# A change to a kernel

A Trainium2 kernel in raw Bass. Each change is traced through the code before it is run; then its result is given, and at the end why.

## The inputs

From the reference program:

~~~python
kernel_name = 'mk_gnn_resnorm_d1_gnn_r8_4d5555'
~~~

The reference program's inputs, by name, type and shape:

~~~text
x: float32 [12500, 128]
src: int32 [200000]
dst: int32 [200000]
edge_type_9: int32 [200000]
L0_gnn_W_msg: float32 [128, 128]
L0_gnn_b_msg: float32 [128]
L0_gnn_edge_embed: float32 [9, 128]
L0_gnn_W_ih: float32 [384, 128]
L0_gnn_W_hh: float32 [384, 128]
L0_gnn_b_ih: float32 [384]
L0_gnn_b_hh: float32 [384]
~~~

## The kernel

This version passes the check below. Parts that the changes do not touch are left out, as marked.

~~~python
import math
import concourse.bass as bass
from concourse import mybir
from contextlib import ExitStack
N, H, E, NT = 12500, 128, 200000, 9
P = 128
G = 4
TILES = 1564
T0 = 428
NG = TILES - T0
GROUPS = NG // G
EP = TILES * P
W = 96
D = 15
NB = 3
DB = D // NB
HI = 98
TAIL = N - (HI - 1) * P
BC = DB * HI
RING = 34
KB = 3
# ... lines 22 to 24 left out
BN = 256
LOW0 = 3 * BN
CB0 = 5
DCAP = BN * CB0
R = 16 * BN
NBLK = (N + BN - 1) // BN
ACC = N + 100
DUMP = N
# ... lines 33 to 42 stand in the diff
BF16 = mybir.dt.bfloat16
F16 = mybir.dt.float16
I32 = mybir.dt.int32
U16 = mybir.dt.uint16
ALU = mybir.AluOpType
ACT = mybir.ActivationFunctionType
AX = mybir.AxisListType.X
# ... lines 50 to 55 stand in the diff
        best = 1
        for k in (2, 3, 4, 5, 6, 8, 12, 16):
            r = (t + k) * P
            per_node = E * E / (2.0 * N * r)
            if place(r) - place(t * P) + 5.5 * math.sqrt(P * k) / per_node + 1 <= D - 1:
                best = k
        best = min(best, T0 - t)
        out.append((t, best))
        t += best
    while len(out) % 4:
# ... lines 66 to 69 left out
DG = dense_groups()
QUADS = len(DG) // 4
# ... lines 72 to 79 left out
STAGES = ("hh", "ms", "ih", "rz", "t2", "th", "yt", "turn", "bn", "sd", "ln")
SLOTS = (("hh", "ms"), ("ih", "rz"), ("t2", "th", "zero"), ("yt",), ("turn",), ("bn", "sd"), ("ln",))
def dense_units():
    units = []
    for q in range(QUADS + 1):
        for s in range(4):
            if q < QUADS:
                t, k = DG[4 * q + s]
                units += [(0.75, ("B", 4 * q + s, e)) for e in range(t, t + k)]
            if q:
                units.append((2.2, ("F", q - 1, s)))
        if q:
            units.append((0.0, ("A", q - 1)))
    return units
# ... lines 94 to 153 stand in the diff
        def sb(name, shape, dt=F32):
            return ctx.enter_context(nc.sbuf_tensor(name, shape, dt))
        def pb(name, shape):
            return ctx.enter_context(nc.psum_tensor(name, shape, F32))
        def sem(name):
            return ctx.enter_context(nc.semaphore(name))
        mem = sb("mem", [P, XS + 2 * (R + W) + 2 * DW])
        xs = mem[:, 0:XS].bitcast(BF16).rearrange("p (c h f) -> p c h f", c=3, h=HI)
        ring = mem[:, XS:XS + 2 * (R + W)].rearrange("p (a n) -> p a n", a=2)
        den = mem[:, XS + 2 * (R + W):XS + 2 * (R + W) + 2 * DW].rearrange("p (a n) -> p a n", a=2)
        whole = mem[:, 0:2 * ACC].rearrange("p (a n) -> p a n", a=2)
# ... lines 165 to 171 stand in the diff
        hiI = bbuf[:, 4664:4664 + T0].bitcast(I32)
        loI = bbuf[:, 5092:5092 + T0].bitcast(I32)
        idx = sb("idx", [P, TILES], I32)
        rel = sb("rel", [P, GROUPS, G], F16)
        key = sb("key", [P, T0], F16)
        lo = sb("lo", [P, T0], F16)
        dre = sb("dre", [P, T0], F16)
        typ = sb("typ", [P, TILES], F16)
        gbI = sb("gbI", [1, GROUPS], I32)
        dbI = sb("dbI", [1, len(DG)], I32)
        chk = bbuf[0:1, 5520:5520 + GROUPS]
        vi = sb("vi", [1, 8])
        flag = sb("flag", [1, 1], I32)
        dbase = sb("dbase", [P, len(DG)])
        dmax = sb("dmax", [1, len(DG)])
        iota = sb("iota", [P, D * HI], F16)
# ... lines 188 to 201 stand in the diff
        md = sb("md", [P, 2, 4])
        cb = sb("cb", [NT, 2, 4 * D])
        wm = sb("wm", [P, H])
        em = sb("em", [NT, H])
        bmb = sb("bmb", [NT, H])
        wih = sb("wih", [P, 3 * H])
        whh = sb("whh", [P, 3 * H])
        bi = sb("bi", [P, 3])
        bh = sb("bh", [P, 3])
        bs = sb("bs", [P, 2])
# ... lines 212 to 222 stand in the diff
        dI = mem[:, 0:512].bitcast(I32).rearrange("p (j e) -> p j e", j=4)
        st = sb("st", [P, 2, 6])
        mv = sb("mv", [P, 2, 2])
        rs = sb("rs", [P, 2])
        sd = sb("sd", [P, 2])
        g_d = nc.dram_tensor("g_scratch", (2 * GP,), F32, kind="Internal").ap()
        d_d = nc.dram_tensor("d_scratch", (2 * DP,), F32, kind="Internal").ap()
        psb = pb("psb", [P, NB, 512])
        psf = pb("psf", [P, 512])
        psg = pb("psg", [P, 512])
# ... lines 233 to 247 stand in the diff
        def read_flag(engine):
            return nc.values_load(flag[0:1, 0:1], engines=[engine], min_val=0, max_val=4 * GP,
                                  skip_runtime_bounds_check_because="a count of violated conditions")
        def store(sp, i):
            n0, n, q = size(ORDER[i])
            sp.wait_ge(S["s_ln"], i + 1)
            sp.dma_start(out[n0:n0 + n, :].rearrange("(p s) h -> p (s h)", s=2),
                         yo[0:q, i % 2, :, :].rearrange("p s h -> p (s h)")).then_inc(s_o[i % 2], 16)
        block = ctx.enter_context(nc.Block())
        @block.sync
        def _(sp):
# ... lines 259 to 265 stand in the diff
            sp.dma_start(gm.rearrange("p a g -> p (a g)"), g_d.partition_broadcast(P)).then_inc(S["s_bg"], 16)
            sp.wait_ge(S["s_md"], 1)
            sp.dma_start(d_d.rearrange("(a p j) -> p a j", a=2, j=4), md[:, :, :]).then_inc(S["s_sd2"], 16)
            sp.wait_ge(S["s_sd2"], 16)
            sp.dma_start(dm.rearrange("p a g -> p (a g)"), d_d.partition_broadcast(P)).then_inc(S["s_bd2"], 16)
            sp.wait_ge(S["s_fl"], 1)
# ... lines 272 to 284 stand in the diff
                    sp.wait_ge(S["s_y"], i - 1)
                sp.dma_start(xb[:, i % 2, 0:n], xT[:, n0:n0 + n]).then_inc(s_x[i % 2], 16)
                if i >= 2:
                    store(sp, i - 2)
            for i in range(NBLK - 2, NBLK):
                store(sp, i)
            for j in range(2):
                sp.wait_ge(s_o[j], 16 * len(ORDER[j::2]))
        @block.gpsimd
        def _(pool):
# ... lines 295 to 303 left out
            def gather(p):
                if p >= RING:
                    pool.wait_ge(S["s_used"], p - RING + 1)
# ... lines 307 to 309 left out
                ).then_inc(s_g[p % RING], 16)
# ... lines 311 to 318 left out
        def _(v):
            cnt = [0]
            def link(ins):
                cnt[0] += 1
                ins.then_inc(S["s_d"], 1)
                v.wait_ge(S["s_d"], cnt[0])
            def more(ins):
                cnt[0] += 1
                ins.then_inc(S["s_d"], 1)
# ... lines 328 to 335 left out
            more(v.memset(vi[:, :], 0.0))
            v.wait_ge(S["s_tl"], 16)
            more(v.tensor_copy(typ[:, :], typI))
            v.wait_ge(S["s_dt"], 16)
# ... lines 340 to 354 stand in the diff
            link(v.tensor_tensor(chk, lbF[:, 1, :], g0, ALU.is_lt))
            link(v.tensor_reduce(vi[:, 2:3], chk, AX, ALU.add))
            for _ in range(2):
                link(v.tensor_scalar(chk, g0, float(LOW0 + R), float(R), ALU.is_ge, ALU.mult))
                link(v.tensor_tensor(g0, g0, chk, ALU.subtract))
            more(v.tensor_scalar(gbI[:, :], g0, float(LOW0), None, ALU.subtract))
            v.wait_ge(S["s_bd2"], 16)
            v.wait_ge(S["s_idx"], 16)
            for j, t, k, n in runs():
                more(v.tensor_reduce(dbase[:, j:j + n],
# ... lines 365 to 382 left out
            link(v.tensor_tensor(chk[:, 0:nd], dmax[:, :], dbase[0:1, :], ALU.subtract))
            link(v.tensor_scalar(chk[:, 0:nd], chk[:, 0:nd], float(D), None, ALU.is_ge))
            link(v.tensor_reduce(vi[:, 4:5], chk[:, 0:nd], AX, ALU.add))
            link(v.tensor_reduce(chk[:, 0:1], vi[:, :], AX, ALU.add))
            v.tensor_copy(flag[:, :], chk[:, 0:1]).then_inc(S["s_fl"], 1)
            v.wait_ge(S["s_w"], 16 * 7)
            more(v.tensor_tensor(em[:, :], em[:, :], bmb[:, :], ALU.add))
            link(v.tensor_tensor(bs[:, :], bi[:, 0:2], bh[:, 0:2], ALU.add))
            v.wait_ge(S["s_io"], 2)
            v.wait_ge(S["s_fl"], 1)
# ... lines 393 to 401 stand in the diff
                    v.wait_ge(S["s_pg"], i + 1)
                    link(v.scalar_tensor_tensor(out=t[:, 0, :], in0=pB[:, 0:n], scalar=bh[:, 2:3],
                                                in1=r[:, 0, :], op0=ALU.add, op1=ALU.mult))
                    v.tensor_tensor(t[:, 1, :], t[:, 0, :], pB[:, BN:BN + n], ALU.add).then_inc(S["s_t2"], 1)
                elif kind == "yt":
                    v.wait_ge(S["s_n"], i + 1)
                    more(v.tensor_tensor(t[:, 0, :], xx, t[:, 2, :], ALU.subtract))
                    more(v.tensor_tensor(t[:, 1, :], xx, t[:, 2, :], ALU.add))
                    v.wait_ge(S["s_d"], cnt[0] - 1)
                    link(v.tensor_tensor(t[:, 0, :], t[:, 0, :], r[:, 1, :], ALU.mult))
                    v.wait_ge(S["s_pg"], i + 1)
                    v.tensor_tensor(yT[:, 0:n], t[:, 0, :], t[:, 1, :], ALU.add).then_inc(S["s_y"], 1)
                elif kind == "bn":
                    v.wait_ge(S["s_pt"], i + 1)
                    for s in range(2):
                        more(v.bn_stats(st[0:q, s, :], pC[0:q, BN + s * H:BN + (s + 1) * H]))
                    for s in range(2):
                        v.wait_ge(S["s_d"], cnt[0] - 1 + s)
                        ins = v.bn_aggr(mv[0:q, s, :], st[0:q, s, :])
                    ins.then_inc(S["s_mv"], 1)
                elif kind == "ln":
                    v.wait_ge(S["s_sd"], i + 1)
                    if i >= 2:
                        v.wait_ge(s_o[i % 2], 16 * (i // 2))
                    link(v.reciprocal(rs[0:q, :], sd[0:q, :]))
                    for s in range(2):
                        ins = v.tensor_scalar(yo[0:q, i % 2, s, :], pC[0:q, BN + s * H:BN + (s + 1) * H],
                                              mv[0:q, s, 0:1], rs[0:q, s:s + 1], ALU.subtract, ALU.mult)
                    ins.then_inc(S["s_ln"], 1)
                    v.wait_ge(S["s_ln"], i + 1)
                elif kind == "zero":
                    v.wait_ge(S["s_pm"], i + 1)
                    v.wait_ge(S["s_acc"], seen)
                    v.memset(ring[:, :, o:o + n], 0.0).then_inc(S["s_acc"], 1)
            linked = cnt[0]
            with v.If(bad == 0):
                settle()
                regs = {}
# ... lines 440 to 450 stand in the diff
                                        ALU.is_equal).then_inc(S["s_oh"], 1)
                    elif it[0] == "B":
                        _, j, e = it
# ... lines 454 to 462 stand in the diff
                def load_bases(table, at, k, hi):
                    _, vals = nc.values_load_multi_w_load_instructions(
                        table[0:1, at:at + k], engines=[ET.DVE], min_val=0, max_val=hi,
                        skip_runtime_bounds_check_because="the least destination of a group is a node")
                    return vals
                def consume(it):
                    seen = BEFORE[it]
                    if it[0] == "G":
                        g = it[1]
                        if g % 4 == 0:
                            for j, q in enumerate(load_bases(gbI, g, min(4, GROUPS - g), R - 1)):
                                regs[g + j] = q
# ... lines 475 to 491 stand in the diff
                        v.tensor_tensor(m, m, ring[:, :, 0:DCAP - LOW0], ALU.add).then_inc(S["s_acc"], 1)
                        v.wait_ge(S["s_acc"], seen + 1)
                        v.memset(ring[:, :, 0:DCAP - LOW0], 0.0).then_inc(S["s_acc"], 1)
                    elif it[0] == "wrap":
                        v.wait_ge(S["s_acc"], seen)
                        m = ring[:, :, 0:W]
                        v.tensor_tensor(m, m, ring[:, :, R:R + W], ALU.add).then_inc(S["s_acc"], 1)
                        v.wait_ge(S["s_acc"], seen + 1)
                        v.memset(ring[:, :, R:R + W], 0.0).then_inc(S["s_acc"], 1)
                    elif it[0] == "A":
                        q = it[1]
                        bases = load_bases(dbI, 4 * q, 4, DCAP - 1)
                        v.wait_ge(S["s_fd"], q + 1)
                        for s in range(4):
                            v.wait_ge(S["s_acc"], seen + max(0, 2 * s - 1))
                            d = den[:, 0, bass.ds(bases[s], D)]
                            v.tensor_tensor(d, d, psf[:, s * D:(s + 1) * D], ALU.add).then_inc(S["s_acc"], 1)
                            if s:
                                v.wait_ge(S["s_acc"], seen + 2 * s)
                            c = den[0:NT, 1, bass.ds(bases[s], D)]
                            v.tensor_tensor(c, c, cb[:, q % 2, s * D:(s + 1) * D], ALU.add).then_inc(S["s_acc"], 1)
# ... lines 513 to 519 stand in the diff
                            ahead.setdefault(own[a - back] if a >= back else ("G", 0), []).append(it)
                for it in ahead[None]:
                    prepare(it)
                for it in ITEMS:
                    consume(it)
                    for nxt in ahead.get(it, []):
                        prepare(nxt)
            with v.Else():
# ... lines 528 to 540 stand in the diff
                                               min_val=0, max_val=DUMP,
                                               skip_runtime_bounds_check_because="a destination is a node")
                            q = whole[:, :, bass.ds(d, 1)]
                            v.tensor_tensor(q, q, g2s[:, :, bass.ds(e, 1)], ALU.add)
                            v.drain()
                        v.drain().then_inc(S["s_sl"], 1)
                v.drain().then_inc(S["s_main"], 1)
                for i, b in enumerate(ORDER):
                    for s in STAGES:
                        final(s, i, b, True, 0)
        @block.tensor
        def _(pe):
            pe.wait_ge(S["s_fl"], 1)
            bad = read_flag(ET.PE)
# ... lines 555 to 560 stand in the diff
                    else:
                        pe.wait_ge(S["s_acc"], seen)
# ... lines 563 to 585 stand in the diff
                    pe.wait_ge(S["s_y"], i + 1)
                    yv = yT[:, 0:n].rearrange("f (p s) -> f s p", s=2)
                    for s in range(2):
                        ins = pe.transpose(pC[0:q, BN + s * H:BN + (s + 1) * H], yv[:, s, :], ident[:, :])
                    ins.then_inc(S["s_pt"], 1)
            with pe.If(bad == 0):
                pe.wait_ge(S["s_id"], 2)
# ... lines 593 to 610 stand in the diff
                        _, j, e = it
                        t_j, k_j = DG[j]
                        first, last = e == t_j, e == t_j + k_j - 1
                        pe.wait_ge(S["s_ok"], e + 1)
                        b = e % KB
                        for i in range(NB):
                            if j and first:
# ... lines 618 to 624 stand in the diff
                        if f == 0:
                            pe.wait_ge(S["s_eb"], 3 * (4 * q + 4))
                            if q == 0:
                                pe.wait_ge(S["s_xl"], XC)
                            else:
                                pe.wait_ge(S["s_acc"], BEFORE[("A", q - 1)] + 8)
                        for h in range(HI * f // PARTS, HI * (f + 1) // PARTS):
                            kk = P if h < HI - 1 else TAIL
                            for c in range(3):
                                ins = pe.matmul(psf[:, 0:4 * D], xs[0:kk, c, h, :], Bb[q % 2][0:kk, h, :],
                                                start=(h == 0 and c == 0), stop=(h == HI - 1 and c == 2),
                                                skip_group_check=True)
                        if f == PARTS - 1:
                            ins.then_inc(S["s_fd"], 1)
                    elif it[0] in STAGES:
# ... lines 640 to 651 stand in the diff
                    for s in STAGES:
                        final(s, i, b, True, 0)
        @block.scalar
        def _(act):
# ... lines 656 to 659 left out
            act.dma_start(bmb[:, :], bmsg.partition_broadcast(NT)).then_inc(S["s_w"], 16)
            act.dma_start(wih[:, :], wihT).then_inc(S["s_w"], 16)
            act.dma_start(whh[:, :], whhT).then_inc(S["s_w"], 16)
            act.dma_start(bi[:, :], bih).then_inc(S["s_w"], 16)
# ... lines 664 to 680 stand in the diff
                elif kind == "th":
                    act.wait_ge(S["s_t2"], i + 1)
                    act.activation(tn[:, 2, 0:n], tn[:, 1, 0:n], ACT.Tanh, bias=bi[:, 2:3]).then_inc(S["s_n"], 1)
                elif kind == "sd":
                    act.wait_ge(S["s_mv"], i + 1)
                    if i:
# ... lines 687 to 708 stand in the diff
                            q, s = j // 4, j % 4
                            act.wait_ge(S["s_kd"], e + 1)
                            if s == 0 and q >= 2:
                                act.wait_ge(S["s_fd"], q - 1)
                                act.wait_ge(S["s_acc"], BEFORE[("A", q - 2)] + 8)
                            if j == 4:
                                act.wait_ge(S["s_xb"], XC)
                            for i in range(NB):
                                o = s * D + i * DB
                                ins = act.copy(Bb[q % 2][:, :, o:o + DB].rearrange("p h d -> p d h"),
                                               psb[:, i, 0:BC].rearrange("p (d h) -> p d h", d=DB))
                                if i == 0:
# ... lines 721 to 731 stand in the diff
    import concourse.bacc as bacc
    from concourse.bass_utils import run_bass_kernel_spmd
    cut = T0 * P
    def lay(a):
        return np.ascontiguousarray(a)
    def turned(a, fill):
        a = np.asarray(a)
        return np.concatenate([a[cut:], np.full(EP - E, fill, a.dtype), a[:cut]])
    def by_tile(a, fill):
        return lay(turned(a, fill).reshape(TILES, P).T)
    def repeated(a, n):
        return np.concatenate([a, np.repeat(a[-1:], n - a.shape[0])])
    x, dst = np.asarray(x), np.asarray(dst)
    arrays = {
# ... lines 746 to 748 left out
        "dstT": by_tile(dst, -1),
        "dstG": repeated(dst[cut:], GP * G * P).reshape(P, 3, G * P),
# ... lines 751 to 757 stand in the diff
        "wihT": lay(np.asarray(L0_gnn_W_ih).T),
        "whhT": lay(np.asarray(L0_gnn_W_hh).T),
        "bih": lay(np.asarray(L0_gnn_b_ih).reshape(3, H).T),
        "bhh": lay(np.asarray(L0_gnn_b_hh).reshape(3, H).T),
    }
    nc = bacc.Bacc("TRN2", target_bir_lowering=False, num_devices=1)
    args = [nc.dram_tensor(f"in_{k}", a.shape, mybir.dt.from_np(a.dtype), kind="ExternalInput").ap()
            for k, a in arrays.items()]
    out = nc.dram_tensor("out_0", (N, H), F32, kind="ExternalOutput").ap()
# ... lines 767 to 769 left out
~~~

## The check

Each version is built for the chip and then run in the instruction-level simulator with its race detector on. The run must end, and the outputs must be finite and agree with the reference within bounds. A version can fail by a data race, a semaphore race, a deadlock, NaN or inf, wrong values, a read of memory that it has not written, or a refusal by the build. The simulator fills memory that was never written with NaN and refuses most reads of bytes that still belong to an earlier tile. The race detector takes semaphore waits and drains, with what follows from them, as order. Queue order serves between TensorE's matmuls and transposes, except in the row-tile case below; on another engine it does not order a compute instruction's write after an earlier compute instruction's read, whatever the distance. It also counts as data races, when nothing orders them, two engines on one PSUM bank and 32-partition quadrant, reads included; two matmuls from different row tiles of one tiling mode into one bank and quadrant; and two Pool instructions in which different Q7 cores both read or both write the same 16 partitions, the cores being counted from each operand's start partition. A wait on an engine's compute instruction covers its earlier compute instructions. Most reads of SBUF or PSUM bytes last written under another tensor's name are refused, padding included.

## Change 1, to the kernel above

~~~diff
--- before.py
+++ after.py
@@ -33,10 +33,13 @@
 EPS = 1e-5
 MARGIN = 130.0
 PARTS = 4
-XC = 7
+XC = 14
 XH = HI // XC
-LEAD = 2
-REST = 20
+LEAD = 5
+REST = 14
+AHEAD = 3
+STEPS = (2, 3)
+SHIFT = 3
 DW = DCAP + D + 1
 XS = 3 * HI * H // 2
 F32 = mybir.dt.float32
@@ -50,6 +53,10 @@
 ET = mybir.EngineType
 def place(rank):
     return N * (rank / E) ** 2
+def width(g):
+    r = min(E, T0 * P + 512 * (g + 1))
+    nodes = 512 * 2.0 * N * r / (E * E)
+    return min(W, 4 * math.ceil((nodes + 7.0 * math.sqrt(512.0) * nodes / 512 + 4) / 4))
 def dense_groups():
     out, t = [], 0
     while t < T0:
@@ -94,60 +101,87 @@
 def schedule():
     units = dense_units()
     total = sum(w for w, _ in units)
-    items, lb, ub, low, clear = [], [], [], LOW0, LOW0 + R
+    items, lb, ub, low, clear = [], [], [], LOW0, LOW0 + 4 * BN
     blocks = list(range(CB0, NBLK))
-    done, spent, busy, late = 0, 0.0, [], False
+    done, spent, active, late = 0, 0.0, [], None
+    def step(more):
+        nonlocal done, low, clear
+        out = []
+        for a in list(active):
+            slot = a.pop(0)
+            for it in slot:
+                if it[0] == "zero":
+                    clear = max(clear, BN * (it[2] + 1) + R)
+            out += slot
+            if not a:
+                active.remove(a)
+        if late is None:
+            free = not active
+        else:
+            free = len(active) < 2 and (not active or len(SLOTS) - len(active[-1]) >= SHIFT - 1)
+        if free and blocks:
+            b = blocks[0]
+            if b < CB0 or more:
+                blocks.pop(0)
+                slots = [[(s, done, b) for s in slot if s != "zero" or b >= CB0] for slot in SLOTS]
+                if b >= CB0:
+                    low = BN * (b + 1)
+                    if b == CB0:
+                        slots[0].insert(0, ("merge",))
+                    elif (BN * b - LOW0) % R == 0:
+                        slots[0].insert(0, ("wrap", b))
+                done += 1
+                active.append(slots)
+        return out
     for g in range(GROUPS):
         lb.append(float(low))
         ub.append(float(clear - W))
-        assert place(min(E, T0 * P + 512 * (g + 1))) + MARGIN < clear - W
+        top = place(min(E, T0 * P + 512 * (g + 1)))
+        assert top + MARGIN < clear - W
         chunks = [[("G", g)]]
-        if g < XC:
-            chunks.append([("X", g)])
+        if g == 0:
+            chunks.append([("dzero",)])
+        if 2 * g <= XC:
+            xi = [("X", c, k) for c, k in ((2 * g - 2, 1), (2 * g, 0), (2 * g - 1, 1), (2 * g + 1, 0))
+                  if 0 <= c < XC]
+            chunks += [[it] for it in xi]
+        if 4 <= 4 + g < R // BN:
+            chunks.append([("clear", 4 + g)])
+            clear = LOW0 + BN * (5 + g)
         while units and g >= LEAD and spent <= total * (g - LEAD) / (GROUPS - REST - LEAD):
             w, u = units.pop(0)
             spent += w
             chunks.append([u])
-        if not units and not late and low > DCAP:
-            late = True
+        if not units and late is None and low > DCAP:
+            late = done
             blocks = list(range(CB0)) + blocks
-        for c in range(2):
-            if not busy and blocks:
-                b = blocks[0]
-                if b < CB0 or place(min(E, T0 * P + 512 * (g + 1))) - MARGIN >= BN * (b + 1) or g == GROUPS - 1:
-                    blocks.pop(0)
-                    busy = [[(s, done, b) for s in slot if s != "zero" or b >= CB0] for slot in SLOTS]
-                    if b >= CB0:
-                        low = BN * (b + 1)
-                        if b == CB0:
-                            busy[0].insert(0, ("merge",))
-                        elif (BN * b - LOW0) % R == 0:
-                            busy[0].insert(0, ("wrap", b))
-                    done += 1
-            if busy:
-                slot = busy.pop(0)
-                for it in slot:
-                    if it[0] == "zero":
-                        clear = BN * (it[2] + 1) + R
-                chunks[0 if c == 0 else (len(chunks) + 1) // 2 if len(chunks) > 1 else -1].extend(slot)
+        n = STEPS[late is not None]
+        for c in range(n):
+            ready = blocks and (top - MARGIN >= BN * (blocks[0] + 1) or g == GROUPS - 1)
+            chunks[(len(chunks) * c) // n].extend(step(ready))
         for c in chunks:
             items += c
-    assert not units and late
-    for slot in busy:
-        items += slot
-    for b in blocks:
-        items += [(s, done, b) for s in STAGES]
-        done += 1
-    return items, lb, ub
-ITEMS, LB, UB = schedule()
+    assert not units and late is not None
+    while active or blocks:
+        items += step(True)
+    return items, lb, ub, late
+ITEMS, LB, UB, LATE = schedule()
+WG = [width(g) for g in range(GROUPS)]
 ORDER = [it[2] for it in ITEMS if it[0] == "hh"]
 def updates_before():
     n, out = 0, {}
     for it in ITEMS:
         out[it] = n
-        n += {"G": 1, "A": 8, "zero": 1, "merge": 2, "wrap": 2}.get(it[0], 0)
+        n += {"G": 1, "A": 8, "zero": 1, "clear": 1, "dzero": 1, "merge": 2, "wrap": 2}.get(it[0], 0)
     return out
 BEFORE = updates_before()
+def wing(i, slow):
+    return 0 if slow or i < LATE else (i - LATE + 1) % 2
+def before(i, slow):
+    j = i - 1
+    while j >= 0 and wing(j, slow) != wing(i, slow):
+        j -= 1
+    return j + 1
 def gnn_kernel(nc, x, xT, srcT, dstT, dstG, dstD, dstE, typT, low, wmT, bmsg, emb, wihT, whhT, bih, bhh, out):
     ctx = ExitStack()
     with ctx:
@@ -165,7 +199,7 @@
         bbufs = sb("bbufs", [P, 2, HI * 4 * D], F16)
         Bb = [bbufs[:, k, :].rearrange("p (h d) -> p h d", h=HI) for k in range(2)]
         bbuf = bbufs[:, :, :].rearrange("p a n -> p (a n)").bitcast(F32)
-        x1 = bbuf[:, HI * 2 * D:HI * 2 * D + XH * H].rearrange("p (h f) -> p h f", h=XH)
+        x1 = bbuf[:, HI * 2 * D:HI * 2 * D + 2 * XH * H].rearrange("p (c h f) -> p c h f", c=2, h=XH)
         gI = bbuf[:, 0:1536].bitcast(I32).rearrange("p (j e) -> p j e", j=3)
         dstI = bbuf[:, 1536:1536 + TILES].bitcast(I32)
         typI = bbuf[:, 3100:3100 + TILES].bitcast(I32)
@@ -188,14 +222,13 @@
         iotaF = sb("iotaF", [P, W])
         ident = sb("ident", [P, P])
         xg = sb("xg", [P, RING, H])
-        ohb = sb("ohb", [P, 2, G, W], BF16)
-        ohf = sb("ohf", [P, 2, G, W])
-        lbF = ohf[0:1, :, :, :].rearrange("p a g w -> p (a g w)")[:, 0:2 * GROUPS].rearrange("p (a g) -> p a g", a=2)
-        tohb = sb("tohb", [P, 2, G, NT], BF16)
+        ohs = sb("ohs", [P, AHEAD, G * W])
+        lbF = ohs[0:1, :, :].rearrange("p a w -> p (a w)")[:, 0:3 * GROUPS].rearrange("p (a g) -> p a g", a=3)
+        tohb = sb("tohb", [P, AHEAD, G, NT], BF16)
         ohk = sb("ohk", [P, KB, D * HI], BF16)
         ohl = sb("ohl", [P, KB, P], BF16)
-        ohd = sb("ohd", [P, KB, D], BF16)
-        tohd = sb("tohd", [P, KB, NT], BF16)
+        ohd = sb("ohd", [P, 2, 4, D], BF16)
+        tohd = sb("tohd", [P, 2, 4, NT], BF16)
         tohs = sb("tohs", [P, NT])
         spare = sb("spare", [P, 1])
         mm = sb("mm", [P, 2, 3])
@@ -212,11 +245,11 @@
         eps = sb("eps", [P, 1])
         xb = sb("xb", [P, 2, BN])
         arena = sb("arena", [P, 8 * BN])
-        x2 = arena[:, 0:XH * H].rearrange("p (h f) -> p h f", h=XH)
-        rz = arena[:, 0:2 * BN].rearrange("p (a n) -> p a n", a=2)
-        tn = arena[:, 2 * BN:5 * BN].rearrange("p (a n) -> p a n", a=3)
-        yT = arena[:, 5 * BN:6 * BN]
-        msg = yT
+        x2 = arena[:, 0:2 * XH * H].rearrange("p (c h f) -> p c h f", c=2, h=XH)
+        temps = [arena[:, 0:6 * BN], mem[:, 0:6 * BN]]
+        rzs = [a[:, 0:2 * BN].rearrange("p (a n) -> p a n", a=2) for a in temps]
+        tns = [a[:, 2 * BN:5 * BN].rearrange("p (a n) -> p a n", a=3) for a in temps]
+        yTs = [a[:, 5 * BN:6 * BN] for a in temps]
         yo = arena[:, 6 * BN:8 * BN].rearrange("p (a s h) -> p a s h", a=2, s=2)
         gm = arena[:, 0:2 * GP].rearrange("p (a g) -> p a g", a=2)
         dm = arena[:, 768:768 + 2 * DP].rearrange("p (a g) -> p a g", a=2)
@@ -233,15 +266,21 @@
         pA = pb("pA", [P, 512])
         pB = pb("pB", [P, 512])
         pC = pb("pC", [P, 512])
+        banks = [(pA[:, :], pB[:, :], pC[:, :]), (psb[:, 0, :], psb[:, 1, :], psb[:, 2, :])]
         g2 = psg[:, 0:2 * W].rearrange("p (a w) -> p a w", a=2)
         g2s = psg[:, 0:2 * P].rearrange("p (a w) -> p a w", a=2)
         names = ("s_idx s_gl s_dl s_dt s_tl s_lb s_w s_io s_id s_d s_mg s_md s_sg s_sd2 s_bg s_bd2 s_fl "
-                 "s_used s_oh s_of s_grp s_acc s_ok  s_kd s_bd s_eb s_fd s_toh s_tr s_sl s_main "
+                 "s_used s_oh s_grp s_acc s_ok  s_kd s_bd s_eb s_fd s_toh s_tr s_sl s_main "
                  "s_pm s_ms s_hh s_pg s_rz s_t2 s_n s_y s_pt s_mv s_sd s_ln s_xd s_xb s_xc s_xe s_xl").split()
         S = {n: sem(n) for n in names}
         s_g = [sem(f"s_g{i}") for i in range(RING)]
         s_x = [sem(f"s_x{i}") for i in range(2)]
         s_o = [sem(f"s_o{i}") for i in range(2)]
+        def onehots(g):
+            w = WG[g]
+            f = ohs[:, g % AHEAD, 0:G * w]
+            halves = f.bitcast(BF16).rearrange("p (g w k) -> p g w k", g=G, k=2)
+            return f.rearrange("p (g w) -> p g w", g=G), halves[:, :, :, 1]
         def size(b):
             n = min(BN, N - b * BN)
             return b * BN, n, n // 2
@@ -259,7 +298,7 @@
             sp.dma_start(gI[:, :, :], dstG).then_inc(S["s_gl"], 16)
             sp.dma_start(dstI, dstT).then_inc(S["s_dt"], 16)
             sp.dma_start(typI, typT).then_inc(S["s_tl"], 16)
-            sp.dma_start(lbF, low.rearrange("o (a g) -> o a g", a=2)).then_inc(S["s_lb"], 16)
+            sp.dma_start(lbF, low.rearrange("o (a g) -> o a g", a=3)).then_inc(S["s_lb"], 16)
             sp.wait_ge(S["s_mg"], 1)
             sp.dma_start(g_d.rearrange("(a p j) -> p a j", a=2, j=3), mm[:, :, :]).then_inc(S["s_sg"], 16)
             sp.wait_ge(S["s_sg"], 16)
@@ -272,13 +311,13 @@
             bad = read_flag(ET.SP)
             with sp.If(bad == 0):
                 for c in range(XC):
-                    if c:
-                        sp.wait_ge(S["s_xb"], c)
+                    if c >= 2:
+                        sp.wait_ge(S["s_xb"], c - 1)
                     h0 = c * XH
                     h1 = min(h0 + XH, HI - 1)
-                    sp.dma_start(x1[:, 0:h1 - h0, :],
+                    sp.dma_start(x1[:, c % 2, 0:h1 - h0, :],
                                  x[h0 * P:h1 * P, :].rearrange("(h p) f -> p h f", p=P)).then_inc(S["s_xd"], 16)
-                sp.dma_start(x1[0:TAIL, XH - 1, :], x[(HI - 1) * P:N, :]).then_inc(S["s_xd"], 16)
+                sp.dma_start(x1[0:TAIL, (XC - 1) % 2, XH - 1, :], x[(HI - 1) * P:N, :]).then_inc(S["s_xd"], 16)
             for i, b in enumerate(ORDER):
                 n0, n, q = size(b)
                 if i >= 2:
@@ -340,15 +379,15 @@
             v.wait_ge(S["s_bg"], 16)
             more(v.tensor_tensor(rel[:, :, :], dstI[:, 0:NG].rearrange("p (g t) -> p g t", t=G),
                                  gm[:, 0, 0:GROUPS].unsqueeze(2).to_broadcast([P, GROUPS, G]), ALU.subtract))
-            v.memset(ring[:, :, :], 0.0)
-            v.memset(den[:, :, :], 0.0)
-            v.memset(psg[:, :], 0.0)
+            more(v.memset(ring[:, :, 0:4 * BN], 0.0))
+            more(v.memset(ring[:, :, R:R + W], 0.0))
+            more(v.memset(psg[:, 0:2 * W], 0.0))
             more(v.memset(eps[:, :], EPS))
             settle()
             v.wait_ge(S["s_lb"], 16)
             g0 = gm[0:1, 0, 0:GROUPS]
             link(v.tensor_tensor(chk, gm[0:1, 1, 0:GROUPS], g0, ALU.subtract))
-            link(v.tensor_scalar(chk, chk, 0.0, None, ALU.is_ge))
+            link(v.tensor_tensor(chk, chk, lbF[:, 2, :], ALU.is_ge))
             link(v.tensor_reduce(vi[:, 0:1], chk, AX, ALU.add))
             link(v.tensor_tensor(chk, lbF[:, 0, :], g0, ALU.is_gt))
             link(v.tensor_reduce(vi[:, 1:2], chk, AX, ALU.add))
@@ -393,9 +432,12 @@
             bad = read_flag(ET.DVE)
             def final(kind, i, b, slow, seen):
                 n0, n, q = size(b)
-                r = rz[:, :, 0:n]
+                k = wing(i, slow)
+                _, pB, pC = banks[k]
+                r = rzs[k][:, :, 0:n]
+                yT = yTs[k]
                 o = (n0 - LOW0) % R
-                t = tn[:, :, 0:n]
+                t = tns[k][:, :, 0:n]
                 xx = xb[:, i % 2, 0:n]
                 if kind == "t2":
                     v.wait_ge(S["s_rz"], 2 * i + 2)
@@ -440,11 +482,11 @@
                 def prepare(it):
                     if it[0] == "G":
                         g = it[1]
-                        b = g % 2
-                        if g >= 2:
-                            v.wait_ge(S["s_grp"], g - 1)
-                        v.tensor_tensor(ohb[:, b, :, :], rel[:, g, :].unsqueeze(2).to_broadcast([P, G, W]),
-                                        iotaF[:, :].unsqueeze(1).to_broadcast([P, G, W]), ALU.is_equal)
+                        b, w = g % AHEAD, WG[g]
+                        if g >= AHEAD:
+                            v.wait_ge(S["s_grp"], g - AHEAD + 1)
+                        v.tensor_tensor(onehots(g)[0], rel[:, g, :].unsqueeze(2).to_broadcast([P, G, w]),
+                                        iotaF[:, 0:w].unsqueeze(1).to_broadcast([P, G, w]), ALU.is_equal)
                         v.tensor_tensor(tohb[:, b, :, :],
                                         typ[:, g * G:g * G + G].unsqueeze(2).to_broadcast([P, G, NT]),
                                         iotaF[:, 0:NT].unsqueeze(1).to_broadcast([P, G, NT]),
@@ -454,9 +496,13 @@
                         b = e % KB
                         if e >= KB:
                             v.wait_ge(S["s_kd"], e - KB + 1)
-                        v.tensor_scalar(ohd[:, b, :], iota[:, 0:D], dre[:, e:e + 1], None, ALU.is_equal)
-                        v.tensor_scalar(tohd[:, b, :], iota[:, 0:NT], typ[:, NG + e:NG + e + 1], None,
-                                        ALU.is_equal)
+                        if e % 4 == 0:
+                            m = e // 4 % 2
+                            v.tensor_tensor(ohd[:, m, :, :], dre[:, e:e + 4].unsqueeze(2).to_broadcast([P, 4, D]),
+                                            iota[:, 0:D].unsqueeze(1).to_broadcast([P, 4, D]), ALU.is_equal)
+                            v.tensor_tensor(tohd[:, m, :, :],
+                                            typ[:, NG + e:NG + e + 4].unsqueeze(2).to_broadcast([P, 4, NT]),
+                                            iota[:, 0:NT].unsqueeze(1).to_broadcast([P, 4, NT]), ALU.is_equal)
                         v.tensor_scalar(ohl[:, b, :], iota[:, 0:P], lo[:, e:e + 1], None, ALU.is_equal)
                         v.tensor_scalar(ohk[:, b, :], iota[:, :], key[:, e:e + 1], None,
                                         ALU.is_equal).then_inc(S["s_ok"], 1)
@@ -475,17 +521,25 @@
                         v.wait_ge(S["s_grp"], g + 1)
                         if seen:
                             v.wait_ge(S["s_acc"], seen)
-                        d = ring[:, :, bass.ds(regs[g], W)]
-                        v.tensor_tensor(d, d, g2[:, :, :], ALU.add).then_inc(S["s_acc"], 1)
+                        d = ring[:, :, bass.ds(regs[g], WG[g])]
+                        v.tensor_tensor(d, d, g2[:, :, 0:WG[g]], ALU.add).then_inc(S["s_acc"], 1)
                     elif it[0] == "X":
-                        c = it[1]
-                        v.wait_ge(S["s_xc"], c + 1)
-                        v.tensor_tensor(x2, x1, xs[:, 0, c * XH:(c + 1) * XH, :],
-                                        ALU.subtract).then_inc(S["s_xb"], 1)
-                        v.wait_ge(S["s_xe"], c + 1)
-                        v.tensor_tensor(xs[:, 2, c * XH:(c + 1) * XH, :], x2, xs[:, 1, c * XH:(c + 1) * XH, :],
-                                        ALU.subtract).then_inc(S["s_xl"], 1)
-                        v.wait_ge(S["s_xl"], c + 1)
+                        _, c, k = it
+                        hs = slice(c * XH, (c + 1) * XH)
+                        if k == 0:
+                            v.wait_ge(S["s_xc"], c + 1)
+                            v.tensor_tensor(x2[:, c % 2, :, :], x1[:, c % 2, :, :], xs[:, 0, hs, :],
+                                            ALU.subtract).then_inc(S["s_xb"], 1)
+                        else:
+                            v.wait_ge(S["s_xe"], c + 1)
+                            v.tensor_tensor(xs[:, 2, hs, :], x2[:, c % 2, :, :], xs[:, 1, hs, :],
+                                            ALU.subtract).then_inc(S["s_xl"], 1)
+                            v.wait_ge(S["s_xl"], c + 1)
+                    elif it[0] == "dzero":
+                        v.memset(den[:, :, :], 0.0).then_inc(S["s_acc"], 1)
+                    elif it[0] == "clear":
+                        o = it[1] * BN
+                        v.memset(ring[:, :, o:o + BN], 0.0).then_inc(S["s_acc"], 1)
                     elif it[0] == "merge":
                         v.wait_ge(S["s_acc"], seen)
                         m = den[:, :, LOW0:DCAP]
@@ -513,7 +567,7 @@
                     elif it[0] in STAGES or it[0] == "zero":
                         final(*it, False, seen)
                 ahead = {None: [("G", 0)]}
-                for kind, back in (("G", 1), ("B", KB - 1)):
+                for kind, back in (("G", AHEAD - 1), ("B", KB - 1)):
                     own = [it for it in ITEMS if it[0] == kind]
                     for a, it in enumerate(own):
                         if it != ("G", 0):
@@ -528,13 +582,14 @@
                 cnt[0] = linked
                 settle()
                 link(v.memset(mem[:, 0:2 * ACC], 0.0))
+                v.drain().then_inc(S["s_sl"], 1)
                 with v.Fori(0, ROUNDS) as i:
                     for s in range(RING):
                         t = i * RING + s
-                        v.wait_ge(S["s_tr"], t)
+                        v.wait_ge(S["s_tr"], t + 1)
                         v.tensor_tensor(tohs[:, :], typ[:, bass.ds(t, 1)].to_broadcast([P, NT]),
                                         iotaF[:, 0:NT], ALU.is_equal).then_inc(S["s_toh"], 1)
-                        v.wait_ge(S["s_tr"], t + 1)
+                        v.wait_ge(S["s_tr"], t + 2)
                         v.memset(spare[:, :], 0.0)
                         with v.Fori(0, P) as e:
                             d = nc.values_load(dstE[0:1, bass.ds(t * P + e, 1)], engines=[ET.DVE],
@@ -555,6 +610,10 @@
             def final(kind, i, b, slow, seen):
                 n0, n, q = size(b)
                 xx = xb[:, i % 2, 0:n]
+                w = wing(i, slow)
+                p = before(i, slow)
+                pA, pB, pC = banks[w]
+                yT = yTs[w]
                 if kind == "hh":
                     if slow:
                         pe.wait_ge(S["s_main"], 1)
@@ -563,23 +622,25 @@
                     o = (n0 - LOW0) % R
                     sums = whole[:, :, n0:n0 + n] if slow else \
                         den[:, :, n0:n0 + n] if b < CB0 else ring[:, :, o:o + n]
-                    if i:
-                        pe.wait_ge(S["s_ln"], i)
+                    if p:
+                        pe.wait_ge(S["s_ln"], p)
+                    if w and p == 0:
+                        pe.wait_ge(S["s_eb"], 3 * len(DG))
                     pe.matmul(pC[:, 0:n], wm[:, :], sums[:, 0, :], start=True, stop=False,
                               skip_group_check=True)
                     pe.matmul(pC[:, 0:n], em[:, :], sums[0:NT, 1, :], start=False, stop=True,
                               skip_group_check=True).then_inc(S["s_pm"], 1)
                     pe.wait_ge(s_x[i % 2], 16 * (i // 2 + 1))
-                    if i:
-                        pe.wait_ge(S["s_rz"], 2 * i)
-                        pe.wait_ge(S["s_t2"], i)
+                    if p:
+                        pe.wait_ge(S["s_rz"], 2 * p)
+                        pe.wait_ge(S["s_t2"], p)
                     for k, (bank, o) in enumerate(((pA, 0), (pA, BN), (pB, 0))):
                         pe.matmul(bank[:, o:o + n], whh[:, k * H:(k + 1) * H], xx, start=(o == 0),
                                   stop=(k == 2), skip_group_check=True)
                 elif kind == "ih":
                     pe.wait_ge(S["s_ms"], i + 1)
                     for k, (bank, o) in enumerate(((pA, 0), (pA, BN), (pB, BN))):
-                        ins = pe.matmul(bank[:, o:o + n], wih[:, k * H:(k + 1) * H], msg[:, 0:n], start=False,
+                        ins = pe.matmul(bank[:, o:o + n], wih[:, k * H:(k + 1) * H], yT[:, 0:n], start=False,
                                         stop=True, skip_group_check=True)
                     ins.then_inc(S["s_pg"], 1)
                 elif kind == "turn":
@@ -593,18 +654,18 @@
                 for it in ITEMS:
                     if it[0] == "G":
                         g = it[1]
-                        b = g % 2
+                        w = WG[g]
+                        oh, oh16 = onehots(g)
                         pe.wait_ge(S["s_oh"], g + 1)
-                        pe.wait_ge(S["s_of"], g + 1)
                         if g:
                             pe.wait_ge(S["s_acc"], BEFORE[("G", g - 1)] + 1)
                         for j in range(G):
                             p = g * G + j
                             pe.wait_ge(s_g[p % RING], 16 * (p // RING + 1))
-                            pe.matmul(g2[:, 0, :], xg[:, p % RING, :], ohf[:, b, j, :], start=(j == 0),
+                            pe.matmul(g2[:, 0, 0:w], xg[:, p % RING, :], oh[:, j, :], start=(j == 0),
                                       stop=(j == G - 1), skip_group_check=True).then_inc(S["s_used"], 1)
                         for j in range(G):
-                            ins = pe.matmul(g2[0:NT, 1, :], tohb[:, b, j, :], ohb[:, b, j, :], start=False,
+                            ins = pe.matmul(g2[0:NT, 1, 0:w], tohb[:, g % AHEAD, j, :], oh16[:, j, :], start=False,
                                             stop=(j == G - 1), skip_group_check=True)
                         ins.then_inc(S["s_grp"], 1)
                     elif it[0] == "B":
@@ -618,7 +679,8 @@
                                 pe.wait_ge(S["s_eb"], 3 * (j - 1) + i + 1)
                             pe.matmul(psb[:, i, 0:BC], ohl[:, b, :], ohk[:, b, i * BC:(i + 1) * BC],
                                       start=first, stop=last, skip_group_check=True)
-                        pe.matmul(psb[0:NT, 0, BC:BC + D], tohd[:, b, :], ohd[:, b, :], start=False,
+                        pe.matmul(psb[0:NT, 0, BC:BC + D], tohd[:, e // 4 % 2, e % 4, :], ohd[:, e // 4 % 2, e % 4, :],
+                                  start=False,
                                   stop=last, skip_group_check=True).then_inc(S["s_kd"], 1)
                     elif it[0] == "F":
                         _, q, f = it
@@ -640,12 +702,13 @@
                         final(*it, False, BEFORE[it])
             with pe.Else():
                 pe.wait_ge(S["s_id"], 2)
+                pe.drain().then_inc(S["s_tr"], 1)
                 with pe.Fori(0, ROUNDS) as i:
                     for s in range(RING):
                         t = i * RING + s
                         pe.wait_ge(s_g[s], (i + 1) * 16)
                         pe.wait_ge(S["s_toh"], t + 1)
-                        pe.wait_ge(S["s_sl"], t)
+                        pe.wait_ge(S["s_sl"], t + 1)
                         pe.transpose(g2s[:, 0, :], xg[:, s, :], ident[:, :]).then_inc(S["s_used"], 1)
                         pe.transpose(g2s[0:NT, 1, :], tohs[:, :], ident[:, :]).then_inc(S["s_tr"], 1)
                 for i, b in enumerate(ORDER):
@@ -664,17 +727,23 @@
             act.dma_start(bh[:, :], bhh).then_inc(S["s_w"], 16)
             act.wait_ge(S["s_fl"], 1)
             bad = read_flag(ET.Activation)
-            def final(kind, i, b):
+            def final(kind, i, b, slow):
                 n0, n, q = size(b)
+                w = wing(i, slow)
+                p = before(i, slow)
+                pA, _, pC = banks[w]
+                rz, tn, msg = rzs[w], tns[w], yTs[w]
                 if kind == "ms":
                     act.wait_ge(S["s_pm"], i + 1)
-                    if i:
-                        act.wait_ge(S["s_pt"], i)
+                    if p:
+                        act.wait_ge(S["s_pt"], p)
+                    if w and p == 0:
+                        act.wait_ge(S["s_fd"], QUADS)
                     act.copy(msg[:, 0:n], pC[:, 0:n]).then_inc(S["s_ms"], 1)
                 elif kind == "rz":
                     act.wait_ge(S["s_pg"], i + 1)
-                    if i:
-                        act.wait_ge(S["s_y"], i)
+                    if p:
+                        act.wait_ge(S["s_y"], p)
                     for k in range(2):
                         act.activation(rz[:, k, 0:n], pA[:, k * BN:k * BN + n], ACT.Sigmoid,
                                        bias=bs[:, k:k + 1]).then_inc(S["s_rz"], 1)
@@ -687,22 +756,16 @@
                         act.wait_ge(S["s_ln"], i)
                     act.activation(sd[0:q, :], mv[0:q, :, 1], ACT.Sqrt, bias=eps[0:q, 0:1]).then_inc(S["s_sd"], 1)
             with act.If(bad == 0):
-                def widen(g):
-                    act.wait_ge(S["s_oh"], g + 1)
-                    if g >= 2:
-                        act.wait_ge(S["s_grp"], g - 1)
-                    act.copy(ohf[:, g % 2, :, :], ohb[:, g % 2, :, :]).then_inc(S["s_of"], 1)
-                widen(0)
                 for it in ITEMS:
-                    if it[0] == "G":
-                        if it[1] + 1 < GROUPS:
-                            widen(it[1] + 1)
-                    elif it[0] == "X":
-                        c = it[1]
-                        act.wait_ge(S["s_xd"], 16 * (c + 1) + (16 if c == XC - 1 else 0))
-                        act.copy(xs[:, 0, c * XH:(c + 1) * XH, :], x1).then_inc(S["s_xc"], 1)
-                        act.wait_ge(S["s_xb"], c + 1)
-                        act.copy(xs[:, 1, c * XH:(c + 1) * XH, :], x2).then_inc(S["s_xe"], 1)
+                    if it[0] == "X":
+                        _, c, k = it
+                        hs = slice(c * XH, (c + 1) * XH)
+                        if k == 0:
+                            act.wait_ge(S["s_xd"], 16 * (c + 1) + (16 if c == XC - 1 else 0))
+                            act.copy(xs[:, 0, hs, :], x1[:, c % 2, :, :]).then_inc(S["s_xc"], 1)
+                        else:
+                            act.wait_ge(S["s_xb"], c + 1)
+                            act.copy(xs[:, 1, hs, :], x2[:, c % 2, :, :]).then_inc(S["s_xe"], 1)
                     elif it[0] == "B":
                         _, j, e = it
                         if e == sum(DG[j]) - 1:
@@ -721,11 +784,11 @@
                                     ins = act.copy(cb[:, q % 2, s * D:(s + 1) * D], psb[0:NT, 0, BC:BC + D])
                                 ins.then_inc(S["s_eb"], 1)
                     elif it[0] in STAGES:
-                        final(*it)
+                        final(*it, False)
             with act.Else():
                 for i, b in enumerate(ORDER):
                     for s in STAGES:
-                        final(s, i, b)
+                        final(s, i, b, True)
 def kernel(x, src, dst, edge_type_9, L0_gnn_W_msg, L0_gnn_b_msg, L0_gnn_edge_embed, L0_gnn_W_ih,
            L0_gnn_W_hh, L0_gnn_b_ih, L0_gnn_b_hh):
     import numpy as np
@@ -751,7 +814,7 @@
         "dstD": repeated(dst[:cut], DP * P).reshape(P, 4, P),
         "dstE": turned(dst, DUMP).reshape(1, EP),
         "typT": by_tile(edge_type_9, 0),
-        "low": np.array([LB + UB], np.float32),
+        "low": np.array([LB + UB + [float(w) for w in WG]], np.float32),
         "wmT": lay(np.asarray(L0_gnn_W_msg).T),
         "bmsg": lay(np.asarray(L0_gnn_b_msg)),
         "emb": lay(np.asarray(L0_gnn_edge_embed)),
~~~

### Trace

1. Hunks in order.
- Constants: `XC = 14`, so `XH = 98 // 14 = 7`; `LEAD`, `REST`, `AHEAD = 3`, `STEPS`, `SHIFT` change the schedule. `width(g)` gives a narrower window per group.
- `schedule()`: items `("X", c, k)`, `("dzero",)`, `("clear", n)`, two blocks active late; `updates_before` gains `clear` and `dzero`; `wing`, `before` are new.
- `x1`, `x2`: two halves each. `ohs` replaces `ohb` and `ohf`; `lbF` gets three rows; `ohd`, `tohd` become [2, 4]. `temps` puts a second set in `mem[:, 0:6 * BN]`, `banks` a second set in `psb`. `s_of` goes.
- SP: x loads run two ahead on `s_xd`.
- DVE: smaller initial memsets, width check, batched one-hots, split X, new items, slow-path handshake.
- PE: widths, bf16 halves of `ohs`, wing waits, slow handshake. ACT: `widen` removed, X split. Host: `low` gets widths.

2. One-hots. GROUPS = 1136/4 = 284, so `lbF` takes 852 of the 3·4·96 = 1152 floats in `ohs`. Its readers are `link`ed before any `prepare`. Does slot reuse race? For g = 3, `v.wait_ge(S["s_grp"], g - AHEAD + 1)` waits for 1, that is group 0's last matmul, which read slot 0. For g = 283 it waits for 281, group 280, and 280 % 3 = 283 % 3 = 1. `prepare(3)` follows `consume(G 1)`, so PE is not starved. The bf16 half at k = 1 is the upper half of fp32 1.0, 0x3F80, which is bf16 1.0. Both operands of the second matmul are bf16. Closed; the removed `s_of` wait goes with `widen` and `ohf`.

3. Dense one-hots. At e = 8, slot m = 0 is rewritten; its last reader is B 3. The wait is `s_kd >= 6`, B 5 finished. At e = 424 the wait is 422 against reader e = 419. T0 = 428 divides by 4, and the last `typ` column is 1136 + 427. `s_ok` for e + 1..e + 3 comes later on the same engine. Closed.

4. Ring clearing. Initially ring columns 0:1024 and R:R+W are zero. At g = 0 `("clear", 4)` zeroes 1024:1280 and `clear` rises to LOW0 + 1280 only afterwards; `ub` is appended before that. The last is g = 11, block 15, columns 3840:4096. Each increments `s_acc` by 1, matched in `updates_before`. A later G waits for `seen`, covering the memset. `dzero` precedes every A for the same reason. Closed.

5. Wings. Wing 1 writes `mem[:, 0:1536]`, part of xs, whose 18816 floats the F matmuls read. ACT's first write there waits for `s_fd >= QUADS`, so all F matmuls have ended; later writes by DVE follow `s_rz`, `s_pg` and the rest. The first PE write to `psb` waits for `s_eb >= 3 * len(DG)`, all evacuations. Reuse within a wing goes by `before`, for example `s_ln >= p`. Shared `mv` and `sd`: starts are separated by at least two slots, so `bn` of i + 1 (slot 5) comes after `ln` of i (slot 6). Closed.

6. X compute. Order is (0,0),(1,0); (0,1),(2,0),(1,1),(3,0); at g = 7, (12,1),(13,1). DVE (2,0) overwrites `x2` half 0 after (0,1), which waited for `s_xe >= 1`, ACT's copy of that half. ACT (0,1) needs `s_xb >= 1`, from DVE (0,0). No cycle. `x1` spans 2940:4732 of `bbuf`, the same 1792 floats as with XH = 14. ACT's `j == 4` wait for `s_xb >= 14`: the first five dense groups are 8, 8, 16, 16 and 16 tiles long by `dense_groups`, so j = 4 closes well after g = 7. The tail's unwritten rows 84:128 of half 1, row 6, hold chunk 11's data, finite. Closed.

7. X loads. Here is the question: does `s_xd` still tell which load has landed? The lines are:
`if c >= 2: sp.wait_ge(S["s_xb"], c - 1)`
then `.then_inc(S["s_xd"], 16)` for every chunk. For c = 0 and c = 1 there is no wait at all, so SP issues both loads at once, each adding 16 to the same `s_xd`. ACT waits, for c = 0,
`act.wait_ge(S["s_xd"], 16 * (c + 1) + ...)`, that is 16, then runs `act.copy(xs[:, 0, hs, :], x1[:, c % 2, :, :])`.
The value 16 can come from chunk 1, or from a mixture of both. The Trainium skill, on why a DMA increments by 16, says that with two DMAs in flight on one semaphore the later one's engine completions can fill the earlier one's count, and its HWDGE ordering text says that completion is not FIFO for an issuing engine. Nothing else orders chunk 0's write before ACT's copy.

8. Middle trip, c = 6: SP waits for `s_xb >= 5`, chunk 4 subtracted. Chunk 5 was issued once `s_xb >= 4` and may be in flight. ACT's wait for chunk 5 is 96, with loads 0..4 giving 80; chunk 6's 16 can give the 96. Last, c = 12: the wait is 208, while chunk 13 and the tail can be in flight after `s_xb >= 12`, which does not need chunk 12. Only c = 13, waiting for all 240, is sound. Before the change `if c: sp.wait_ge(S["s_xb"], c)` kept one chunk in flight (plus the tail, counted in the last wait). The other streams, `s_x[i % 2]`, `s_o[i % 2]`, `s_g[p % RING]`, have a semaphore per slot; this one has not. The suspicion stands.

9. Slow path. PE's drain gives `s_tr` 1 and DVE's gives `s_sl` 1; t = 0 waits 1, then 2, so no deadlock. `psg` columns 192:256 on partitions 9 and up are no longer zeroed, yet `g2s` reads 0:256 on all partitions. That would be a read of unwritten PSUM, but only where `flag` is nonzero; the sorted drawn destinations are meant to give 0.

10. Weighing. The `s_xd` fault sits on the fast path, at the first load, and the missing order holds for any schedule: two outstanding increments can each meet the wait for 16. It is also a possible data race on `x1`, but the cause is a wait that different increments can satisfy, so a semaphore race is the likelier report. The `psg` matter needs the slow path and ranks last. The forecast is failure by a semaphore race on `s_xd`.

Verdict before the run: it fails with a semaphore race (chance of passing: 12 in 100).

### Result

The version failed with a semaphore race.

~~~text
SemaphoreRace: Activation (I-35180) waits for semaphore $142 s_xd >= 16, which can be met by SP (I-70) (incremented it to 16) and also by SP (I-71) (incremented it to 32): on hardware the wait may pass after either.
~~~

## Trying a fix

Steps 7 and 8 found this fault: Activation's wait for `s_xd >= 16`, meant for chunk 0, can be met by SP (I-70) or SP (I-71), the unordered loads of chunks 0 and 1. A semaphore per `x1` half separates them and keeps two loads in flight.

~~~diff
--- before.py
+++ after.py
@@ -272,8 +272,9 @@
         names = ("s_idx s_gl s_dl s_dt s_tl s_lb s_w s_io s_id s_d s_mg s_md s_sg s_sd2 s_bg s_bd2 s_fl "
                  "s_used s_oh s_grp s_acc s_ok  s_kd s_bd s_eb s_fd s_toh s_tr s_sl s_main "
-                 "s_pm s_ms s_hh s_pg s_rz s_t2 s_n s_y s_pt s_mv s_sd s_ln s_xd s_xb s_xc s_xe s_xl").split()
+                 "s_pm s_ms s_hh s_pg s_rz s_t2 s_n s_y s_pt s_mv s_sd s_ln s_xb s_xc s_xe s_xl").split()
         S = {n: sem(n) for n in names}
         s_g = [sem(f"s_g{i}") for i in range(RING)]
         s_x = [sem(f"s_x{i}") for i in range(2)]
+        s_xd = [sem(f"s_xd{i}") for i in range(2)]
         s_o = [sem(f"s_o{i}") for i in range(2)]
         def onehots(g):
@@ -317,6 +318,7 @@
                     h1 = min(h0 + XH, HI - 1)
                     sp.dma_start(x1[:, c % 2, 0:h1 - h0, :],
-                                 x[h0 * P:h1 * P, :].rearrange("(h p) f -> p h f", p=P)).then_inc(S["s_xd"], 16)
-                sp.dma_start(x1[0:TAIL, (XC - 1) % 2, XH - 1, :], x[(HI - 1) * P:N, :]).then_inc(S["s_xd"], 16)
+                                 x[h0 * P:h1 * P, :].rearrange("(h p) f -> p h f", p=P)).then_inc(s_xd[c % 2], 16)
+                sp.dma_start(x1[0:TAIL, (XC - 1) % 2, XH - 1, :],
+                             x[(HI - 1) * P:N, :]).then_inc(s_xd[(XC - 1) % 2], 16)
             for i, b in enumerate(ORDER):
                 n0, n, q = size(b)
@@ -762,5 +764,5 @@
                         hs = slice(c * XH, (c + 1) * XH)
                         if k == 0:
-                            act.wait_ge(S["s_xd"], 16 * (c + 1) + (16 if c == XC - 1 else 0))
+                            act.wait_ge(s_xd[c % 2], 16 * (c // 2 + 1) + (16 if c == XC - 1 else 0))
                             act.copy(xs[:, 0, hs, :], x1[:, c % 2, :, :]).then_inc(S["s_xc"], 1)
                         else:
~~~

Load c follows `s_xb >= c - 1`, hence Activation's wait and copy for chunk c - 2, so an uncounted increment on its half comes after that wait. Chunk 13 waits for 128: seven odd chunks plus the tail, both last loads counted. One semaphore is added, and 86 are visible with the ring's. The first fault stopped the run early, so the wings and the ring clearing remain unproved and carry most of the risk. Chance of passing: 77 in 100.

The patched version passed the check.

The pass confirms that one count per `x1` half settles the race; the patched version was not run on a chip. It cures the fault: two chunks may still be in flight, and nothing of the change is given up; the price is one more semaphore. Wings and ring clearing passed only together, not hunk by hunk. Untouched and worth mending is the slow path, where `g2s` reads `psg` columns 192:256 that are no longer zeroed.

## Why change 1 failed

The rule comes from the Trainium skill's DMA page: two DMAs in flight on one semaphore can fill each other's count, so only a count that includes both says that either has landed.

The earlier kernel was protected by `if c: sp.wait_ge(S["s_xb"], c)`, which let a chunk start only after the one before it had been consumed.

A chip would be harmed: the page reports stale partitions seen on trn2 with such sharing, so the copy could read unlanded `x1` bytes.

The trace in hindsight. Step 7 decided it, naming the missing wait at c = 0 and c = 1. Step 8's numbers recount correctly: 96 against 80 for chunk 5, 208 for c = 12, and 240 for c = 13.

The patched version keeps the one-hots, ring clearing, wings and X order of steps 2 to 6 and passed, so those closures stand for the checked path. Step 9's matter of `psg` also remains in it. The slow path needs a nonzero `flag`, and no output shows that it was run. The wait that the message names stands only under `with act.If(bad == 0)`, so the failing run read a `flag` of 0, as step 9 expected of the drawn destinations.

To carry over. When a change lets a DMA stream run one load further ahead by loosening the issuer's wait, check that each load in flight at once has its own completion semaphore, or that the consumer waits for the full total of all of them.
